# Running counts for top-k slot selection and MoE expert positions: cross-window prefix moved from VectorE to TensorE accumulation

A Trainium2 kernel in raw Bass, reviewed for correctness before it was run.

## The reference

~~~python
import numpy as np
import jax
import jax.numpy as jnp
def _softmax(x, axis=-1):
    return jax.nn.softmax(x, axis=axis)
def _gelu(x):
    return jax.nn.gelu(x, approximate=True)
def _silu(x):
    return jax.nn.silu(x)
def _sigmoid(x):
    return jax.nn.sigmoid(x)
def _layernorm(x, axis=-1, eps=1e-05):
    m = jnp.mean(x, axis=axis, keepdims=True)
    v = jnp.var(x, axis=axis, keepdims=True)
    return (x - m) / jnp.sqrt(v + eps)
def _scatter_add(tgt, idx, src, axis=0):
    return tgt.at[idx].add(src)
def _segment_sum(src, seg, n):
    return jax.ops.segment_sum(src, seg, n)
kernel_name = 'mk_sandwich_d1_jaxref_r8_66b27e'
def setup_inputs(seed: int=0):
    np.random.seed(seed)
    _w = jnp.asarray
    def _L0_attn_setup():
        import jax, jax.numpy as jnp
        import numpy as np
        H = 16
        HD = 64
        W = 128
        G = 32
        EPS = 1e-06
        NEG = -1e+30
        key = jax.random.key(seed)
        ks = jax.random.split(key, 7)
        B, S, D = (1, 1024, 128)
        inner = H * HD
        s = 0.02
        return {'x': jax.random.normal(ks[0], (B, S, D), jnp.float32), 'norm_w': jnp.ones((D,), jnp.float32), 'w_q': jax.random.normal(ks[1], (D, inner), jnp.float32) * s, 'w_k': jax.random.normal(ks[2], (D, inner), jnp.float32) * s, 'w_v': jax.random.normal(ks[3], (D, inner), jnp.float32) * s, 'w_out': jax.random.normal(ks[4], (inner, D), jnp.float32) * s, 'scorer_w': jax.random.normal(ks[5], (D, 1), jnp.float32) * s, 'scorer_b': jnp.zeros((1,), jnp.float32)}
    _L0_attn_in = _L0_attn_setup()
    def _L0_ffn_setup():
        import jax, jax.numpy as jnp
        import numpy as np
        NUM_EXPERTS = 8
        CAPACITY = 80
        key = jax.random.key(seed)
        ks = jax.random.split(key, 5)
        D, E, F = (128, NUM_EXPERTS, 512)
        inputs = jax.random.normal(ks[0], (2, 256, D), dtype=jnp.float32)
        gate_w = jax.random.normal(ks[1], (D, E), dtype=jnp.float32) * 0.02
        gate_b = jnp.zeros((E,), dtype=jnp.float32)
        w1 = jax.random.normal(ks[2], (E, D, F), dtype=jnp.float32) * 0.02
        b1 = jnp.zeros((E, F), dtype=jnp.float32)
        w2 = jax.random.normal(ks[3], (E, F, D), dtype=jnp.float32) * 0.02
        b2 = jnp.zeros((E, D), dtype=jnp.float32)
        return {'inputs': inputs, 'gate_w': gate_w, 'gate_b': gate_b, 'w1': w1, 'b1': b1, 'w2': w2, 'b2': b2}
    _L0_ffn_in = _L0_ffn_setup()
    _d = {'L0_attn_x': _L0_attn_in['x'], 'L0_attn_norm_w': _L0_attn_in['norm_w'], 'L0_attn_w_q': _L0_attn_in['w_q'], 'L0_attn_w_k': _L0_attn_in['w_k'], 'L0_attn_w_v': _L0_attn_in['w_v'], 'L0_attn_w_out': _L0_attn_in['w_out'], 'L0_attn_scorer_w': _L0_attn_in['scorer_w'], 'L0_attn_scorer_b': _L0_attn_in['scorer_b'], 'L0_ffn_gate_w': _L0_ffn_in['gate_w'], 'L0_ffn_gate_b': _L0_ffn_in['gate_b'], 'L0_ffn_w1': _L0_ffn_in['w1'], 'L0_ffn_b1': _L0_ffn_in['b1'], 'L0_ffn_w2': _L0_ffn_in['w2'], 'L0_ffn_b2': _L0_ffn_in['b2']}
    _x0 = _d['L0_attn_x']
    _d['L0_attn_x'] = jax.random.normal(jax.random.fold_in(jax.random.key(seed), 1), (1, 2048, 128), dtype=_x0.dtype)
    del _x0
    return _d
def reference(L0_attn_x, L0_attn_norm_w, L0_attn_w_q, L0_attn_w_k, L0_attn_w_v, L0_attn_w_out, L0_attn_scorer_w, L0_attn_scorer_b, L0_ffn_gate_w, L0_ffn_gate_b, L0_ffn_w1, L0_ffn_b1, L0_ffn_w2, L0_ffn_b2):
    def _L0_attn_ref(x, norm_w, w_q, w_k, w_v, w_out, scorer_w, scorer_b):
        import jax, jax.numpy as jnp
        import numpy as np
        H = 16
        HD = 64
        W = 128
        G = 32
        EPS = 1e-06
        NEG = -1e+30
        B, S, D = x.shape
        h = x * jax.lax.rsqrt(jnp.mean(x * x, axis=-1, keepdims=True) + EPS) * norm_w
        def proj(w):
            return jnp.einsum('bsd,de->bse', h, w).reshape(B, S, H, HD).transpose(0, 2, 1, 3)
        q, k, v = (proj(w_q), proj(w_k), proj(w_v))
        scale = HD ** (-0.5)
        nW = S // W
        qw = q.reshape(B, H, nW, W, HD)
        kw = k.reshape(B, H, nW, W, HD)
        vw = v.reshape(B, H, nW, W, HD)
        ll = jnp.einsum('bhnqd,bhnkd->bhnqk', qw, kw) * scale
        cm = jnp.tril(jnp.ones((W, W), bool))
        ll = jnp.where(cm, ll, NEG).reshape(B, H, S, W)
        scores = (jnp.einsum('bsd,do->bso', h, scorer_w) + scorer_b)[..., 0]
        _, idx = jax.lax.top_k(scores, G)
        kg = jnp.take_along_axis(k, idx[:, None, :, None], axis=2)
        vg = jnp.take_along_axis(v, idx[:, None, :, None], axis=2)
        lg = jnp.einsum('bhsd,bhgd->bhsg', q, kg) * scale
        pos = jnp.arange(S)
        gmask = idx[:, None, None, :] <= pos[None, None, :, None]
        lg = jnp.where(gmask, lg, NEG)
        attn = jax.nn.softmax(jnp.concatenate([ll, lg], axis=-1), axis=-1)
        a_loc = attn[..., :W].reshape(B, H, nW, W, W)
        o = jnp.einsum('bhnqk,bhnkd->bhnqd', a_loc, vw).reshape(B, H, S, HD)
        o = o + jnp.einsum('bhsg,bhgd->bhsd', attn[..., W:], vg)
        o = o.transpose(0, 2, 1, 3).reshape(B, S, H * HD)
        return x + jnp.einsum('bse,ed->bsd', o, w_out)
    def _L0_ffn_ref(inputs, gate_w, gate_b, w1, b1, w2, b2):
        import jax, jax.numpy as jnp
        import numpy as np
        NUM_EXPERTS = 8
        CAPACITY = 80
        D = inputs.shape[-1]
        tokens = inputs.reshape(-1, D)
        logits = tokens @ gate_w + gate_b
        probs = jax.nn.softmax(logits, axis=-1)
        expert_idx = jnp.argmax(probs, axis=-1)
        mask1 = jax.nn.one_hot(expert_idx, NUM_EXPERTS, dtype=jnp.float32)
        pos = jnp.sum(jnp.cumsum(mask1, axis=0) * mask1, axis=-1) - 1.0
        pos = pos.astype(jnp.int32)
        keep = (pos < CAPACITY).astype(jnp.float32)
        gate_prob = jnp.sum(probs * mask1, axis=-1)
        pos_oh = jax.nn.one_hot(pos, CAPACITY, dtype=jnp.float32)
        sec_mask = mask1[:, :, None] * pos_oh[:, None, :] * keep[:, None, None]
        combine_weights = sec_mask * gate_prob[:, None, None]
        dispatch = jnp.einsum('nec,nd->ecd', sec_mask, tokens)
        h = jax.nn.gelu(jnp.einsum('ecd,edf->ecf', dispatch, w1) + b1[:, None, :])
        expert_out = jnp.einsum('ecf,efd->ecd', h, w2) + b2[:, None, :]
        out = jnp.einsum('nec,ecd->nd', combine_weights, expert_out)
        return out.reshape(inputs.shape)
    x = L0_attn_x
    x = x + _layernorm(_L0_attn_ref(_layernorm(x, axis=-1), L0_attn_norm_w, L0_attn_w_q, L0_attn_w_k, L0_attn_w_v, L0_attn_w_out, L0_attn_scorer_w, L0_attn_scorer_b), axis=-1)
    x = x + _layernorm(_L0_ffn_ref(_layernorm(x, axis=-1), L0_ffn_gate_w, L0_ffn_gate_b, L0_ffn_w1, L0_ffn_b1, L0_ffn_w2, L0_ffn_b2), axis=-1)
    return x
_drawn_inputs = setup_inputs
def setup_inputs(seed=0):
    import zlib
    import numpy as np
    out = dict(_drawn_inputs(seed))
    spreads = {'L0_attn_norm_w': (1.0, 0.2),
     'L0_ffn_gate_b': (0.0, 0.1),
     'L0_ffn_b1': (0.0, 0.1),
     'L0_ffn_b2': (0.0, 0.1)}
    factors = {'L0_attn_w_q': 3.087, 'L0_attn_w_k': 3.775}
    for name, (base, spread) in spreads.items():
        noise = np.random.default_rng([zlib.crc32(name.encode()), seed]).standard_normal(out[name].shape)
        drawn = base * np.exp(spread * noise) if base else spread * noise
        out[name] = jnp.asarray(drawn.astype(out[name].dtype))
    for name, factor in factors.items():
        out[name] = (out[name] * factor).astype(out[name].dtype)
    return out
~~~

## The kernel before

This version passed the check below.

Parts that the change does not touch are left out, as marked.

~~~python
from contextlib import ExitStack
import concourse.bass as bass
from concourse import mybir
def build(nc, x, norm_w, w_q, w_k, w_v, w_out, scorer_w, scorer_b, gate_w, gate_b, w1, b1, w2, b2, out):
    f32, f16, u32 = mybir.dt.float32, mybir.dt.float16, mybir.dt.uint32
    ALU, ACT, AX = mybir.AluOpType, mybir.ActivationFunctionType, mybir.AxisListType
    RED = bass.bass_isa.ReduceOp
    P = 128
    S, D = x.shape[1], x.shape[2]
    INNER = w_q.shape[1]
    HD = 64
    H = INNER // HD
    NW = S // P
    G = 32
    K1 = P + G
    CH = INNER // P
    GRP = 4
    NG = H // GRP
    E, F = w1.shape[0], w1.shape[2]
    CAP = 80
    SLOTS = E * CAP
    FC = F // P
    NEG = -2e38
    RMS_EPS, LN_EPS = 1e-6, 1e-5
    WS = 16.0
    EXPONENT = 0x7F800000
    ctx = ExitStack()
    with ctx:
        def sb(name, shape, dt=f32):
            return ctx.enter_context(nc.sbuf_tensor(name, shape, dt))
        def sem(name):
            return ctx.enter_context(nc.semaphore(name))
        X = sb("X", [P, NW, D])
        XN = sb("XN", [P, NW, D])
        GF = sb("GF", [P, NW, D])
        GH, GL = sb("GH", [P, NW, D], f16), sb("GL", [P, NW, D], f16)
        GTH, GTL = sb("GTH", [P, NW, K1], f16), sb("GTL", [P, NW, K1], f16)
        WB = sb("WB", [P, 5 * INNER])
        WF = [WB[:, i * INNER:(i + 1) * INNER] for i in range(4)]
        WPH, WPL = sb("WPH", [P, 4 * INNER], f16), sb("WPL", [P, 4 * INNER], f16)
        MH, ML = (t[:, 0:H * P].rearrange("p (h n) -> p h n", n=P) for t in (WPH, WPL))
        WVH, WVL = (t[:, 2 * INNER:3 * INNER] for t in (WPH, WPL))
        WOH, WOL = (t[:, 3 * INNER:4 * INNER] for t in (WPH, WPL))
# ... lines 44 to 49 left out
        ident = sb("ident", [P, P])
        upper = sb("upper", [P, P], f16)
        ones = sb("ones", [P, P], f16)
        mask = sb("mask", [P, K1])
        iota_g = sb("iota_g", [P, G])
        iota_s = sb("iota_s", [P, SLOTS], f16)
        ntok = sb("ntok", [P, NW])
        rev_e, base_e = sb("rev_e", [P, E]), sb("base_e", [P, E])
# ... lines 58 to 63 left out
        mv = sb("mv", [P, NW, 2])
        vtmp, rstd, rms, std = (sb(n, [P, NW]) for n in ("vtmp", "rstd", "rms", "std"))
        wmax, wred, wpow, winv, wsc = (sb(n, [P, 4]) for n in ("wmax", "wred", "wpow", "winv", "wsc"))
        msc, cneg = sb("msc", [P, 1]), sb("cneg", [P, 1])
        gs, vg_eps, nb_g, nb_x = (sb(n, [P, NW]) for n in ("gs", "vg_eps", "nb_g", "nb_x"))
        cy, ch = sb("cy", [P, 1]), sb("ch", [P, 1])
        w1max2 = sb("w1max2", [P, 2])
        w1max, w1red, w1pow, w1sc = (sb(n, [P, 1]) for n in ("w1max", "w1red", "w1pow", "w1sc"))
        scol = sb("scol", [P, NW])
        srow, t16 = sb("srow", [NW, P]), sb("t16", [NW, G])
        tmax = sb("tmax", [P, 8])
        gteq = sb("gteq", [P, NW, 2])
        gteq16, gtex16 = sb("gteq16", [P, NW, 2], f16), sb("gtex16", [P, NW, 2], f16)
        PAD = 64
        pfa, pfb = sb("pfa", [P, PAD + NW * E]), sb("pfb", [P, PAD + NW * E])
        tot16, ngt, need = sb("tot16", [P, 1], f16), sb("ngt", [P, 1]), sb("need", [P, 1])
        keq, kslot, gslot = (sb(n, [P, NW]) for n in ("keq", "kslot", "gslot"))
        OH = sb("OH", [P, NW, G], f16)
        gi_c, ntok16 = sb("gi_c", [P, G]), sb("ntok16", [P, NW], f16)
        GM = sb("GM", [P, NW, G])
        HGH, HGL = sb("HGH", [P, 4, G], f16), sb("HGL", [P, 4, G], f16)
        AH, AL = sb("AH", [P, H, P], f16), sb("AL", [P, H, P], f16)
        WQT, WKT = (t[:].rearrange("p h n -> p (h n)").bitcast(f32) for t in (AH, AL))
        VF = sb("VF", [P, INNER])
        VH, VL = sb("VH", [P, INNER], f16), sb("VL", [P, INNER], f16)
        VGH, VGL = sb("VGH", [P, NG, GRP * HD], f16), sb("VGL", [P, NG, GRP * HD], f16)
        SM, PR = sb("SM", [P, 2, GRP, K1]), sb("PR", [P, 2, GRP, K1])
        SM_flat = SM[:].rearrange("p a h k -> p (a h k)")
        tall = SM_flat[:, 0:NW * G]
        mn, ssum, rinv = (sb(n, [P, 2, GRP]) for n in ("mn", "ssum", "rinv"))
        PG = sb("PG", [P, GRP, G])
        PTH, PTL = sb("PTH", [P, 2, GRP, P], f16), sb("PTL", [P, 2, GRP, P], f16)
        PGH, PGL = sb("PGH", [P, 2, P], f16), sb("PGL", [P, 2, P], f16)
        OS = sb("OS", [P, INNER])
        OTH, OTL = sb("OTH", [P, CH, P], f16), sb("OTL", [P, CH, P], f16)
        R = sb("R", [P, D])
        ra = sb("ra", [P, D])
        X1 = sb("X1", [P, NW, D])
        s1, m1, v1, r1 = sb("s1", [P, 6]), sb("m1", [P, 2]), sb("v1", [P, 1]), sb("r1", [P, 1])
        s2, m2, v2, r2 = sb("s2", [P, 6]), sb("m2", [P, 2]), sb("v2", [P, 1]), sb("r2", [P, 1])
        T, TH, TL = GF, GH, GL
        TT = X[:].rearrange("p w d -> p (w d)")
        L, L2, Lm = sb("L", [P, NW, E]), sb("L2", [P, NW, E]), sb("Lm", [P, NW, E])
        lmax, rv, esum, gp, gp2 = (sb(n, [P, NW]) for n in ("lmax", "rv", "esum", "gp", "gp2"))
        M16, MX16 = sb("M16", [P, NW, E], f16), sb("MX16", [P, NW, E], f16)
        pos, ebase, kept, slot1, slotv, gix = (sb(n, [P, NW]) for n in ("pos", "ebase", "kept", "slot1", "slotv", "gix"))
        gidx = sb("gidx", [P, NW], u32)
        SEC = WB[:].bitcast(f16).rearrange("p (w s) -> p w s", s=SLOTS)
        DTH, DTL = sb("DTH", [P, SLOTS], f16), sb("DTL", [P, SLOTS], f16)
        HA = SM_flat[:, 0:2 * FC * CAP].rearrange("p (a s) -> p a s", a=2)
        HS = sb("HS", [P, E, FC, CAP])
        EO = PR[:].rearrange("p a h k -> p (a h k)")[0:CAP, 0:E * (D + 2)].rearrange("p (e d) -> p e d", d=D + 2)
        st_e = sb("st_e", [CAP, E, 6])
        Y = sb("Y", [P, NW, D + 2])
        OUT = XN
        ps = [ctx.enter_context(nc.psum_tensor(f"ps{i}", [P, 512], f32)) for i in range(8)]
        SB_, PJ = [ps[0], ps[1]], [ps[2], ps[3]]
        PTG, OB, MISC = ps[5], ps[6], ps[7]
        PT, PTB = ps[4], [ps[4], ps[7]]
        YB = OB[:, GRP * HD:GRP * HD + D]
        MB = [ps[0], ps[1], ps[4], ps[5]]
        def product_at(h):
            return h % 2 * (H // 2) + h // 2
        def product(h):
            i = product_at(h)
            return MB[i // 4][:, (i % 4) * P:(i % 4 + 1) * P]
        BANKS = (0, 2, 1, 3)
        def heads_in(t, i):
            h = [h for h in range(H) if product_at(h) // 4 == i]
            return t[:, h[0]:h[-1] + 1:2, :]
        top_dram = nc.dram_tensor("top_scratch", [NW, G], f32, kind="Internal").ap()
        eo_dram = nc.dram_tensor("expert_scratch", [SLOTS + 1, D + 2], f32, kind="Internal").ap()
# ... lines 136 to 143 left out
        dve_chain, pool_chain, act_chain = sem("dve_chain"), sem("pool_chain"), sem("act_chain")
        (c_scol, c_srow, c_t16, c_sel, c_cum, c_ngt, c_tot, c_oh, c_hg, c_hgs, c_gir, c_gk, c_wt, c_wts,
         c_mm, c_wn, c_g2, c_nbg, c_nbx, c_xn, c_ws, c_wvoh, c_wvol, c_w1max, c_w1red, c_w1sc, c_vg, c_vgh, c_vgl, c_b1) = map(
            sem, ("c_scol", "c_srow", "c_t16", "c_sel", "c_cum", "c_ngt", "c_tot", "c_oh", "c_hg", "c_hgs",
                  "c_gir", "c_gk", "c_wt", "c_wts", "c_mm", "c_wn", "c_g2", "c_nbg",
                  "c_nbx", "c_xn", "c_ws", "c_wvoh", "c_wvol", "c_w1max", "c_w1red", "c_w1sc", "c_vg", "c_vgh", "c_vgl", "c_b1"))
# ... lines 150 to 164 left out
        XL = 4
        LO, HI = slice(0, NW // 2), slice(NW // 2, NW)
        FIRST = ["a0", "a1", "a2", "a3", "v0"]
        STEP = [["a0", "v1"], ["oT1", "a1"], ["a2", "v0"], ["a3", "oT0"]]
# ... lines 169 to 196 left out
        def later(w, j, k):
            w, j = (w, j + k) if j + k < NG else (w + 1, j + k - NG)
            return None if isinstance(w, int) and w == NW else (w, j)
        def at_start(w, j):
            return isinstance(w, int) and w == 0 and j < 2
        with nc.Block() as block:
            @block.sync
# ... lines 204 to 227 left out
            def _(pool):
                g = nc.gpsimd
                g.memset(mhalf[:], -0.5)
                g.memset(ident[:], 0.0)
                g.memset(upper[:], 1.0)
                g.memset(ones[:], 1.0)
                g.memset(mask[:, 0:P], 0.0)
                g.memset(zero_row[:], 0.0)
                g.memset(epscol[:], LN_EPS)
                g.memset(VGH[:], 0.0)
                g.memset(VGL[:], 0.0)
                g.memset(half_of[:], 1.0)
                g.memset(pfa[:], 0.0)
                g.memset(pfb[:], 0.0)
                g.iota(iota_g[:], pattern=[[1, G]], base=1, channel_multiplier=0, allow_small_or_imprecise_dtypes=True)
                g.iota(iota_s[:], pattern=[[1, SLOTS]], base=0, channel_multiplier=0,
                       allow_small_or_imprecise_dtypes=True)
                g.iota(ntok[:], pattern=[[P, NW]], base=0, channel_multiplier=1, allow_small_or_imprecise_dtypes=True)
                g.iota(rev_e[:], pattern=[[-1, E]], base=E, channel_multiplier=0, allow_small_or_imprecise_dtypes=True)
                g.iota(base_e[:], pattern=[[CAP, E]], base=0, channel_multiplier=0,
                       allow_small_or_imprecise_dtypes=True).then_inc(pool_chain, 1)
                pool.wait_ge(pool_chain, 1)
                g.affine_select(out=ident[:], in_=ident[:], compare_op=ALU.not_equal, fill=1.0, base=0,
                                pattern=[[-1, P]], channel_multiplier=1)
                g.affine_select(out=upper[:], in_=upper[:], compare_op=ALU.is_ge, fill=0.0, base=0,
                                pattern=[[1, P]], channel_multiplier=-1)
                g.affine_select(out=mask[:, 0:P], in_=mask[:, 0:P], compare_op=ALU.is_ge, fill=NEG, base=0,
# ... lines 255 to 259 left out
                g.dma_start(eo_dram[SLOTS:SLOTS + 1, :], zero_row[:]).then_inc(zrow_out, 16)
                for i, (src, dst, c) in enumerate(((vg_eps, gs, HI), (vg_eps, gs, LO), (vtmp, rstd, slice(0, NW)))):
                    pool.wait_ge(c_stat, 1)
                    g.tensor_tensor(dst[:, c], src[:, c], mhalf[:, c], ALU.pow).then_inc(c_rstd, 1)
                    if i == 1:
                        pool.wait_ge(c_wmax, 1)
# ... lines 266 to 271 left out
                def ln_pow(n, var, vt, r):
                    pool.wait_ge(var_ready, n)
                    g.tensor_tensor(vt[:], var[:, 1:2], epscol[:], ALU.add).then_inc(eps_added, 1)
                    pool.wait_ge(eps_added, n)
                    g.tensor_tensor(r[:], vt[:], mhalf[:, 0:1], ALU.pow).then_inc(ln_rstd, 1)
                def split_v(half, unit, readers, splits_before):
                    v_s = slice(half * 512, (half + 1) * 512)
                    pool.wait_ge(unit_hi, unit + 1)
                    if readers is not None:
                        pool.wait_ge(pv_done, readers)
                        pool.wait_ge(v_split, splits_before)
                    g.tensor_tensor(idle_q[:], mhalf[:, 0:1], mhalf[:, 0:1], ALU.add)
                    g.tensor_scalar(VH[:, v_s], VF[:, v_s], 1.0, None, ALU.mult).then_inc(v_head, 1)
                    pool.wait_ge(v_head, splits_before + 1)
                    g.tensor_tensor(VL[:, v_s], VF[:, v_s], VH[:, v_s], ALU.subtract).then_inc(v_split, 1)
                def body(w, first=False, last=False):
                    split_v(1, unit_no("v1", w), None if first else w * 4, w * 2 + 1)
                    if not first:
# ... lines 290 to 294 left out
                def add_x(w):
                    pool.wait_ge(ra_ready, w)
                    g.tensor_tensor(X1[:, w - 1, :], ra[:], X[:, w - 1, :], ALU.add).then_inc(x1_ready, 1)
                split_v(0, 4, None, 0)
                body(0, first=True)
# ... lines 300 to 322 left out
            def _(act):
# ... lines 324 to 361 left out
                for i, hi in ((2, WVH), (3, WOH)):
                    a_.activation(WF[i], WF[i], ACT.Copy, scale=wsc[:, i:i + 1]).then_inc(c_ws, 1)
                    act.wait_ge(c_ws, i - 1)
                    a_.activation(hi, WF[i], ACT.Copy).then_inc(c_wvoh, 1)
                def head_of(unit, dst, bank):
                    act.wait_ge(unit_done, unit + 1)
                    a_.activation(dst, bank[:], ACT.Copy).then_inc(unit_hi, 1)
                def dest(name):
                    half = int(name[-1])
# ... lines 371 to 399 left out
                def take_pg(w, j):
# ... lines 401 to 403 left out
                    a_.activation(PG[:], PR[:, j % 2, :, P:K1], ACT.Copy).then_inc(pg_ready, 1)
                def body(w, first=False):
                    for j in range(NG):
                        p = j % 2
# ... lines 408 to 467 left out
            def _(dve):
# ... lines 469 to 482 left out
                link(v.tensor_scalar(vtmp[:], mv[:, :, 1], LN_EPS, None, ALU.add))
                v.scalar_tensor_tensor(vg_eps[:], vtmp[:], RMS_EPS, mv[:, :, 1], ALU.mult, ALU.add).then_inc(c_stat, 1)
                dve.wait_ge(ld_nw, 16)
                link(v.tensor_reduce(nwabs[:], nwcol[:], AX.X, ALU.max, apply_absolute_value=True))
# ... lines 487 to 515 left out
                link(last)
                v.tensor_scalar(scol[:], scol[:], sbcol[:], None, ALU.add).then_inc(c_scol, 1)
                rests_of_gt(2)
                rests_of_gt(3)
# ... lines 520 to 530 left out
                dve.wait_ge(c_srow, 1)
                link(v.tensor_copy(srow[:], MISC[0:NW, 0:P]))
                for r in range(G // 8):
                    link(v.max(t16[:, 8 * r:8 * r + 8], srow[:]))
                    if r < G // 8 - 1:
                        link(v.match_replace(srow[:], t16[:, 8 * r:8 * r + 8], srow[:], -3e38))
                dve.sem_inc(c_t16, 1)
                def rest_of(unit, dst, hi, bank):
                    dve.wait_ge(unit_hi, unit + 1)
                    v.tensor_tensor(dst, bank[:], hi, ALU.subtract).then_inc(unit_lo, 1)
                def parts(name):
                    half = int(name[-1])
                    return [t[:, half * 4:(half + 1) * 4, :].rearrange("p c n -> p (c n)") for t in
                            {"a": (AL, AH), "o": (OTL, OTH)}[name[0]]]
                for n, i in enumerate(BANKS):
                    dve.wait_ge(c_wh, n + 1)
                    v.scalar_tensor_tensor(heads_in(ML, i), MB[i][:].rearrange("p (h n) -> p h n", n=P), msc[:],
                                           heads_in(MH, i), ALU.mult, ALU.subtract).then_inc(c_wl, 1)
                dve.wait_ge(c_rstd, 3)
                v.scalar_tensor_tensor(nb_x[:], mv[:, :, 0], -1.0, rstd[:], ALU.mult, ALU.mult).then_inc(c_nbx, 1)
                dve.wait_ge(top_in, 16)
                for r in range(G // 8):
                    link(v.max(tmax[:], tall[:]))
                    if r < G // 8 - 1:
                        link(v.match_replace(tall[:], tmax[:], tall[:], -3e38))
                        rest_of(r, *parts(FIRST[r]), PJ[r % 2])
                v.tensor_scalar(gteq[:, :, 0], scol[:], tmax[:, 7:8], None, ALU.is_gt)
                link(v.tensor_scalar(gteq[:, :, 1], scol[:], tmax[:, 7:8], None, ALU.is_equal))
                dve.wait_ge(c_pool, 1)
                def window_prefix(src, n):
                    a, b = pfa, pfb
                    link(v.tensor_copy(a[:, PAD:PAD + NW * n], src))
                    k = n
                    while k < NW * n:
                        link(v.tensor_tensor(b[:, PAD:PAD + NW * n], a[:, PAD:PAD + NW * n],
                                             a[:, PAD - k:PAD + NW * n - k], ALU.add))
                        a, b = b, a
                        k *= 2
                    return a
                pf = window_prefix(gteq[:].rearrange("p w e -> p (w e)"), 2)
                v.tensor_copy(gteq16[:], gteq[:])
                v.tensor_copy(tot16[:], pf[:, PAD + 2 * NW - 2:PAD + 2 * NW - 1])
                v.tensor_copy(gtex16[:].rearrange("p w e -> p (w e)"), pf[:, PAD - 2:PAD + 2 * NW - 2]).then_inc(c_sel, 1)
                rest_of(3, *parts(FIRST[3]), PJ[1])
                dve.wait_ge(c_cum, 1)
                cum = MISC[:, 128:128 + 2 * NW].rearrange("p (w e) -> p w e", e=2)
                link(v.tensor_copy(ngt[:], MISC[:, 192:193]))
                link(v.tensor_scalar(need[:], ngt[:], -1.0, float(G), ALU.mult, ALU.add))
                link(v.tensor_scalar(keq[:], cum[:, :, 1], need[:], None, ALU.is_le))
                link(v.tensor_tensor(keq[:], keq[:], gteq[:, :, 1], ALU.mult))
                link(v.tensor_scalar(kslot[:], cum[:, :, 1], ngt[:], None, ALU.add))
                link(v.tensor_tensor(kslot[:], kslot[:], keq[:], ALU.mult))
                link(v.tensor_tensor(gslot[:], cum[:, :, 0], gteq[:, :, 0], ALU.mult))
                link(v.tensor_tensor(gslot[:], gslot[:], kslot[:], ALU.add))
                v.tensor_copy(ntok16[:], ntok[:])
                link(v.tensor_tensor(OH[:], gslot[:].unsqueeze(2).broadcast_to([P, NW, G]),
                                     iota_g[:].unsqueeze(1).broadcast_to([P, NW, G]), ALU.is_equal))
                dve.sem_inc(c_oh, 1)
                dve.wait_ge(c_gir, 1)
                link(v.tensor_copy(gi_c[:], MISC[:, 256:256 + G]))
                link(v.tensor_tensor(GM[:], gi_c[:].unsqueeze(1).broadcast_to([P, NW, G]),
                                     ntok[:].unsqueeze(2).broadcast_to([P, NW, G]), ALU.is_gt))
# ... lines 593 to 596 left out
                dve.wait_ge(c_hgs, 1)
                for src, dst in ((HGH, GTH), (HGL, GTL)):
                    last = v.tensor_copy(dst[:, :, P:K1], src[:, 0:1, :].broadcast_to([P, NW, G]))
                last.then_inc(c_gk, 1)
                dve.wait_ge(c_vgh, 1)
                for half in range(2):
                    for i in range(GRP):
                        src = PT if half == 0 else OB
                        dst = (slice(i * G, (i + 1) * G), slice(half * 2, half * 2 + 2), slice(i * HD, (i + 1) * HD))
                        last = v.tensor_tensor(
                            VGL[dst], src[i * G:(i + 1) * G, :].rearrange("p (j i d) -> p j i d", j=2, i=GRP)[:, :, i, :],
                            VGH[dst], ALU.subtract)
                last.then_inc(c_vgl, 1)
                dve.wait_ge(c_xn, 1)
                dve.wait_ge(c_b1, 1)
                v.tensor_copy(b1c[:], MISC[:, 448:448 + E * FC]).then_inc(y_read, 1)
                def maxima(w, j):
                    if j == 0:
# ... lines 615 to 664 left out
                def take_t(w):
                    dve.wait_ge(ln_rstd, w * 2)
                    dve.wait_ge(var_ready, w * 2)
                    v.tensor_scalar(T[:, w - 1, :], X1[:, w - 1, :], m2[:, 0:1], r2[:], ALU.subtract, ALU.mult
                                    ).then_inc(t_ready, 1)
                def body(w, first=False):
                    for j in range(NG):
                        ahead = later(w, j, 2)
# ... lines 673 to 700 left out
                invert(0, 0)
                body(0, first=True)
                with dve.Fori(1, NW - 2, 2) as w:
                    body(w)
# ... lines 705 to 708 left out
                dve.wait_ge(ld_moe, 32)
                v.tensor_reduce(w1max2[:, 0:1], w1_sb[:, 0:E // 2], AX.XY, ALU.max, apply_absolute_value=True)
                take_r(NW)
                take_ra(NW)
                take_x1(NW)
                take_t(NW)
                link(v.tensor_reduce(w1max2[:, 1:2], w1_sb[:, E // 2:E], AX.XY, ALU.max, apply_absolute_value=True))
                v.tensor_reduce(w1max[:], w1max2[:], AX.X, ALU.max).then_inc(c_w1max, 1)
                dve.wait_ge(lg_done, 1)
                link(v.tensor_tensor(L[:], MISC[:, 0:NW * E].rearrange("p (w e) -> p w e", e=E),
                                     gb_sb[:].unsqueeze(1).broadcast_to([P, NW, E]), ALU.add))
                link(v.tensor_reduce(lmax[:], L[:], AX.X, ALU.max))
                lmax_b = lmax[:].unsqueeze(2).broadcast_to([P, NW, E])
                v.tensor_tensor(Lm[:], L[:], lmax_b, ALU.subtract).then_inc(lm_ready, 1)
                link(v.tensor_tensor(L[:], L[:], lmax_b, ALU.is_equal))
                link(v.tensor_tensor(L[:], L[:], rev_e[:].unsqueeze(1).broadcast_to([P, NW, E]), ALU.mult))
                link(v.tensor_reduce(rv[:], L[:], AX.X, ALU.max))
                link(v.tensor_tensor(L[:], L[:], rv[:].unsqueeze(2).broadcast_to([P, NW, E]), ALU.is_equal))
                link(v.memset(pfa[:, 0:PAD], 0.0))
                pf = window_prefix(L[:].rearrange("p w e -> p (w e)"), E)
                v.tensor_copy(M16[:], L[:])
                v.tensor_copy(MX16[:].rearrange("p w e -> p (w e)"), pf[:, PAD - E:PAD + NW * E - E]).then_inc(m_ready, 1)
                dve.wait_ge(c_w1red, 1)
                link(v.tensor_scalar(w1red[:], w1red[:], 1e-30, None, ALU.max))
                link(v.tensor_scalar(w1pow[:].bitcast(u32), w1red[:].bitcast(u32), EXPONENT, None, ALU.bitwise_and))
                link(v.reciprocal(w1sc[:], w1pow[:]))
                v.tensor_scalar(ch[:], w1pow[:], 1 / WS, None, ALU.mult)
                v.tensor_scalar(w1sc[:], w1sc[:], WS, None, ALU.mult).then_inc(c_w1sc, 1)
                dve.wait_ge(le_ready, 1)
                link(v.tensor_reduce(esum[:], L2[:], AX.X, ALU.add))
                v.reciprocal(gp[:], esum[:])
                link(v.tensor_tensor(L2[:], L[:], base_e[:].unsqueeze(1).broadcast_to([P, NW, E]), ALU.mult))
                link(v.tensor_reduce(ebase[:], L2[:], AX.X, ALU.add))
                dve.wait_ge(mcum, 1)
                link(v.tensor_tensor(L[:], MISC[:, 128:128 + NW * E].rearrange("p (w e) -> p w e", e=E), L[:], ALU.mult))
                link(v.tensor_reduce(pos[:], L[:], AX.X, ALU.add))
                v.tensor_scalar(kept[:], pos[:], float(CAP), None, ALU.is_le)
                link(v.tensor_tensor(slot1[:], pos[:], ebase[:], ALU.add))
                link(v.tensor_tensor(slot1[:], slot1[:], kept[:], ALU.mult))
                link(v.tensor_scalar(slotv[:], slot1[:], -1.0, None, ALU.add))
                for w in range(NW):
                    v.tensor_scalar(SEC[:, w, :], iota_s[:], slotv[:, w:w + 1], None, ALU.is_equal).then_inc(sec_ready, 1)
                link(v.tensor_scalar(gix[:], kept[:], -float(SLOTS + 1), float(SLOTS + 1), ALU.mult, ALU.add))
                link(v.tensor_tensor(gix[:], gix[:], slotv[:], ALU.add))
                v.tensor_copy(gidx[:], gix[:]).then_inc(idx_ready, 1)
                for i in range(4):
# ... lines 755 to 763 left out
                def bias_out(e):
                    dve.wait_ge(e_done, e + 1)
                    link(v.tensor_tensor(EO[:, e, 0:D], ps[6 + e % 2][0:CAP, 0:D], b2b[0:CAP, e, :], ALU.add))
                    dve.sem_inc(eo_sb, 1)
                    link(v.bn_stats(st_e[:, e, :], EO[:, e, 0:D]))
                    v.bn_aggr(EO[:, e, D:D + 2], st_e[:, e, :]).then_inc(eo_rows, 1)
                for e in range(E):
# ... lines 771 to 773 left out
                    v.scalar_tensor_tensor(HA[:, e % 2, :].rearrange("p (c s) -> p c s", s=CAP),
                                           ps[2 + e % 4][:, 0:FC * CAP].rearrange("p (c s) -> p c s", s=CAP), ch[:],
                                           b1c[:, e * FC:(e + 1) * FC].unsqueeze(2).broadcast_to([P, FC, CAP]),
                                           ALU.mult, ALU.add).then_inc(h_sum, 1)
                    if e >= 1:
                        bias_out(e - 1)
                bias_out(E - 1)
                link(v.tensor_tensor(gp2[:], gp[:], gp[:], ALU.mult))
                for i in range(NW // XL):
                    c = slice(i * XL, (i + 1) * XL)
                    dve.wait_ge(gathered[i], 16 * XL)
                    link(v.tensor_tensor(vtmp[:, c], Y[:, c, D + 1], gp2[:, c], ALU.mult))
                    v.tensor_scalar(vtmp[:, c], vtmp[:, c], LN_EPS, None, ALU.add).then_inc(fin_var, 1)
                    dve.wait_ge(fin_std, i + 1)
                    link(v.reciprocal(rstd[:, c], std[:, c]))
                    link(v.tensor_tensor(rms[:, c], rstd[:, c], rstd[:, c], ALU.mult))
                    v.tensor_tensor(rstd[:, c], rstd[:, c], gp[:, c], ALU.mult)
                    link(v.tensor_tensor(rms[:, c], rms[:, c], vtmp[:, c], ALU.mult))
                    link(v.tensor_scalar(rms[:, c], rms[:, c], -0.5, 1.5, ALU.mult, ALU.add))
                    link(v.tensor_tensor(rms[:, c], rms[:, c], rstd[:, c], ALU.mult))
                    for w in range(i * XL, (i + 1) * XL):
                        last = v.tensor_scalar(OUT[:, w, :], Y[:, w, 0:D], Y[:, w, D:D + 1], rms[:, w:w + 1],
                                               ALU.subtract, ALU.mult)
                    link(last)
                    v.tensor_tensor(OUT[:, c, :], OUT[:, c, :], X1[:, c, :], ALU.add).then_inc(fin_add, 1)
            @block.tensor
            def _(pe):
                mm, tr = nc.tensor.matmul, nc.tensor.transpose
                def three(dst, lh, ll, rh, rl, start, stop):
                    mm(dst, lh, rh, start=start, stop=False)
                    mm(dst, lh, rl, start=False, stop=False)
                    return mm(dst, ll, rh, start=False, stop=stop)
                pe.wait_ge(c_pool, 1)
                for i in range(4):
                    if i % 2 == 0:
                        pe.wait_ge(c_wn, i // 2 + 1)
                    for k in range(4):
                        c = (i % 2) * 4 + k
                        last = tr(MB[i][:, k * P:(k + 1) * P], WF[i // 2][:, c * P:(c + 1) * P], ident[:])
                    last.then_inc(c_wt, 1)
                def turn_g(i):
                    if i >= 2:
                        pe.wait_ge(c_gtl, i - 1)
                    for k in range(4):
                        last = tr(PJ[i % 2][:, k * P:(k + 1) * P], GF[:, 4 * i + k, :], ident[:])
                    last.then_inc(c_gt, 1)
                def products(heads):
                    for h in heads:
                        rows, cols = slice((h % 2) * HD, (h % 2 + 1) * HD), slice(h // 2 * P, (h // 2 + 1) * P)
                        last = mm(product(h), WQT[rows, cols], WKT[rows, cols], start=True, stop=True)
                        if h % 8 >= 6:
                            last.then_inc(c_mm, 1)
# ... lines 826 to 833 left out
                pe.wait_ge(c_scol, 1)
                tr(MISC[0:NW, 0:P], scol[:], ident[:]).then_inc(c_srow, 1)
                products(range(H // 2, H))
                def weight_unit(name, w, bank):
                    k = int(name[-1])
                    gh, gl = GTH[:, w, 0:P], GTL[:, w, 0:P]
                    if name[0] == "v":
                        f = slice(k * 512, (k + 1) * 512)
                        last = three(bank[:], gh, gl, WVH[:, f], WVL[:, f], True, True)
                    else:
                        for c in range(4):
                            h = 4 * k + c
                            last = three(bank[:, c * P:(c + 1) * P], MH[:, h, :], ML[:, h, :], gh, gl, True, True)
                    last.then_inc(unit_done, 1)
                pe.wait_ge(c_wl, 4)
                pe.wait_ge(c_gtl, 4)
                for i, name in enumerate(FIRST):
                    if name[0] == "v":
                        pe.wait_ge(c_wvol, 1)
                    if i >= 2:
                        wait_bank(pe, name, -1)
                    weight_unit(name, 0, PJ[i % 2])
                pe.wait_ge(c_sel, 1)
                mm(MISC[:, 128:128 + 2 * NW], upper[:], gteq16[:].rearrange("p w e -> p (w e)"), start=True, stop=False)
                mm(MISC[:, 128:128 + 2 * NW], ones[:], gtex16[:].rearrange("p w e -> p (w e)"), start=False, stop=True)
                mm(MISC[:, 192:193], ones[:], tot16[:], start=True, stop=True).then_inc(c_cum, 1)
                pe.wait_ge(c_oh, 1)
                for w in range(NW):
                    last = mm(MISC[:, 256:256 + G], ntok16[:, w:w + 1].broadcast_to([P, P]), OH[:, w, :],
                              start=(w == 0), stop=(w == NW - 1))
                last.then_inc(c_gir, 1)
                pe.wait_ge(c_gl, 1)
                for part, src in ((0, GH), (G, GL)):
                    for w in range(NW):
                        last = mm(PT[:, part:part + G], src[:, w, :], OH[:, w, :], start=(w == 0), stop=(w == NW - 1))
                last.then_inc(c_hg, 1)
                pe.wait_ge(c_hgs, 1)
                hgh, hgl = (t[:].rearrange("p a g -> p (a g)") for t in (HGH, HGL))
                for half, bank in enumerate((PT, OB)):
                    f = slice(half * 512, (half + 1) * 512)
                    last = three(bank[:], hgh, hgl, WVH[:, f], WVL[:, f], True, True)
                last.then_inc(c_vg, 1)
                pe.wait_ge(ld_small, 16 * 7)
                tr(MISC[:, 448:448 + E * FC], b1r[:], ident[0:E * FC, 0:E * FC]).then_inc(c_b1, 1)
                pe.wait_ge(c_gk, 1)
                pe.wait_ge(c_vgl, 1)
                pe.wait_ge(c_wvol, 2)
                def scores(w, j, made):
# ... lines 882 to 884 left out
                    for a in range(2):
                        for b in range(2):
                            h = GRP * j + 2 * a + b
                            last = three(SB_[a][:, b * K1:(b + 1) * K1], AH[:, h, :], AL[:, h, :], GTH[:, w, :], GTL[:, w, :],
                                         True, True)
                        last.then_inc(scores_done, 1)
                def turn_probs(w, j):
# ... lines 892 to 926 left out
                def project(w):
# ... lines 928 to 932 left out
                    last.then_inc(y_done, 1)
                def body(w, first=False):
                    for j in range(NG):
                        n = later(w, j, 2)
# ... lines 937 to 956 left out
                turn_probs(0, 0)
                body(0, first=True)
                with pe.Fori(1, NW - 2, 2) as w:
                    body(w)
# ... lines 961 to 967 left out
                def logits(i):
                    pe.wait_ge(tt_sb, i + 1)
                    for w in range(i * NW // 4, (i + 1) * NW // 4):
                        last = mm(MISC[:, w * E:(w + 1) * E], TT[:, w * P:(w + 1) * P], gw_sb[:], start=True, stop=True)
                    if i == 3:
                        last.then_inc(lg_done, 1)
# ... lines 974 to 976 left out
                values(NW - 1, NG - 1)
                wait_bank(pe, "oT1", NW)
                turn_o("oT1", NW)
                pe.wait_ge(pt_lo, 4 * NW)
                logits(0)
                logits(1)
                project(NW)
                turn_t(2)
                logits(2)
                turn_t(3)
                logits(3)
                pe.wait_ge(m_ready, 1)
                me = MISC[:, 128:128 + NW * E]
                mm(me, upper[:], M16[:].rearrange("p w e -> p (w e)"), start=True, stop=False)
                mm(me, ones[:], MX16[:].rearrange("p w e -> p (w e)"), start=False, stop=True).then_inc(mcum, 1)
                pe.wait_ge(tt_sb, 4)
                for w in range(NW):
                    pe.wait_ge(sec_ready, w + 1)
                    pe.wait_ge(tl_ready, w // 4 + 1)
                    for src in (TH, TL):
                        a, b = (w == 0 and src is TH), (w == NW - 1 and src is TL)
                        mm(ps[0][:], src[:, w, :], SEC[:, w, 0:512], start=a, stop=b)
                        last = mm(ps[1][:, 0:SLOTS - 512], src[:, w, :], SEC[:, w, 512:SLOTS], start=a, stop=b)
                last.then_inc(disp_done, 1)
                pe.wait_ge(dt_lo, 2)
                def down(e):
                    pe.wait_ge(h_act, e + 1)
                    if e >= 2:
                        pe.wait_ge(eo_sb, e - 1)
                    for c in range(FC):
                        last = mm(ps[6 + e % 2][0:CAP, 0:D], HS[:, e, c, :], w2_sb[:, e, c, :], start=(c == 0), stop=(c == FC - 1))
                    last.then_inc(e_done, 1)
                for e in range(E):
# ... lines 1010 to 1013 left out
                    for c in range(FC):
                        f = slice(c * P, (c + 1) * P)
                        last = three(ps[2 + e % 4][:, c * CAP:(c + 1) * CAP], W1H[:, e, f], W1L[:, e, f],
                                     DTH[:, s], DTL[:, s], True, True)
                    last.then_inc(h_done, 1)
                    if e >= 2:
# ... lines 1020 to 1022 left out
_INS = ['L0_attn_x', 'L0_attn_norm_w', 'L0_attn_w_q', 'L0_attn_w_k', 'L0_attn_w_v', 'L0_attn_w_out',
        'L0_attn_scorer_w', 'L0_attn_scorer_b', 'L0_ffn_gate_w', 'L0_ffn_gate_b', 'L0_ffn_w1', 'L0_ffn_b1',
        'L0_ffn_w2', 'L0_ffn_b2']
def kernel(**inputs):
# ... lines 1027 to 1029 left out
    from concourse.bass_utils import run_bass_kernel_spmd as _run
    nc = _bacc.Bacc("TRN2", target_bir_lowering=False, num_devices=1)
    arrays, args = {}, []
    for name in _INS:
        a = _np.ascontiguousarray(inputs[name])
        arrays[f"in_{name}"] = a
        args.append(nc.dram_tensor(f"in_{name}", a.shape, _mybir.dt.from_np(a.dtype), kind="ExternalInput").ap())
    shape = inputs['L0_attn_x'].shape
    args.append(nc.dram_tensor("out_0", shape, _mybir.dt.float32, kind="ExternalOutput").ap())
# ... lines 1039 to 1042 left out
~~~

## The change

The kernel needs an inclusive running count over 2048 tokens twice: once to place the top-32 tokens in slots, once to give each token its position within its expert. The earlier version built an exclusive prefix over the 16 windows on VectorE with a chain of linked shifted adds in `pfa`/`pfb`, then fed it to a second matmul. The new `running_count` keeps the triangular matmul and adds the earlier windows by accumulating fifteen all-ones matmuls into the same PSUM columns, each reading the unshifted flags and writing further right. This removes the serial VectorE chain, four SBUF buffers and their memsets; one short `tensor_reduce` supplies the total that the prefix used to give.

~~~diff
--- before.py
+++ after.py
@@ -72,12 +72,10 @@
         scol = sb("scol", [P, NW])
         srow, t16 = sb("srow", [NW, P]), sb("t16", [NW, G])
         tmax = sb("tmax", [P, 8])
         gteq = sb("gteq", [P, NW, 2])
-        gteq16, gtex16 = sb("gteq16", [P, NW, 2], f16), sb("gtex16", [P, NW, 2], f16)
-        PAD = 64
-        pfa, pfb = sb("pfa", [P, PAD + NW * E]), sb("pfb", [P, PAD + NW * E])
-        tot16, ngt, need = sb("tot16", [P, 1], f16), sb("ngt", [P, 1]), sb("need", [P, 1])
+        gteq16 = sb("gteq16", [P, NW, 2], f16)
+        tot16, tot, ngt, need = sb("tot16", [P, 1], f16), sb("tot", [P, 1]), sb("ngt", [P, 1]), sb("need", [P, 1])
         keq, kslot, gslot = (sb(n, [P, NW]) for n in ("keq", "kslot", "gslot"))
         OH = sb("OH", [P, NW, G], f16)
         gi_c, ntok16 = sb("gi_c", [P, G]), sb("ntok16", [P, NW], f16)
         GM = sb("GM", [P, NW, G])
@@ -104,9 +102,9 @@
         T, TH, TL = GF, GH, GL
         TT = X[:].rearrange("p w d -> p (w d)")
         L, L2, Lm = sb("L", [P, NW, E]), sb("L2", [P, NW, E]), sb("Lm", [P, NW, E])
         lmax, rv, esum, gp, gp2 = (sb(n, [P, NW]) for n in ("lmax", "rv", "esum", "gp", "gp2"))
-        M16, MX16 = sb("M16", [P, NW, E], f16), sb("MX16", [P, NW, E], f16)
+        M16 = sb("M16", [P, NW, E], f16)
         pos, ebase, kept, slot1, slotv, gix = (sb(n, [P, NW]) for n in ("pos", "ebase", "kept", "slot1", "slotv", "gix"))
         gidx = sb("gidx", [P, NW], u32)
         SEC = WB[:].bitcast(f16).rearrange("p (w s) -> p w s", s=SLOTS)
         DTH, DTL = sb("DTH", [P, SLOTS], f16), sb("DTL", [P, SLOTS], f16)
@@ -236,10 +234,8 @@
                 g.memset(epscol[:], LN_EPS)
                 g.memset(VGH[:], 0.0)
                 g.memset(VGL[:], 0.0)
                 g.memset(half_of[:], 1.0)
-                g.memset(pfa[:], 0.0)
-                g.memset(pfb[:], 0.0)
                 g.iota(iota_g[:], pattern=[[1, G]], base=1, channel_multiplier=0, allow_small_or_imprecise_dtypes=True)
                 g.iota(iota_s[:], pattern=[[1, SLOTS]], base=0, channel_multiplier=0,
                        allow_small_or_imprecise_dtypes=True)
                 g.iota(ntok[:], pattern=[[P, NW]], base=0, channel_multiplier=1, allow_small_or_imprecise_dtypes=True)
@@ -556,22 +552,11 @@
                         rest_of(r, *parts(FIRST[r]), PJ[r % 2])
                 v.tensor_scalar(gteq[:, :, 0], scol[:], tmax[:, 7:8], None, ALU.is_gt)
                 link(v.tensor_scalar(gteq[:, :, 1], scol[:], tmax[:, 7:8], None, ALU.is_equal))
                 dve.wait_ge(c_pool, 1)
-                def window_prefix(src, n):
-                    a, b = pfa, pfb
-                    link(v.tensor_copy(a[:, PAD:PAD + NW * n], src))
-                    k = n
-                    while k < NW * n:
-                        link(v.tensor_tensor(b[:, PAD:PAD + NW * n], a[:, PAD:PAD + NW * n],
-                                             a[:, PAD - k:PAD + NW * n - k], ALU.add))
-                        a, b = b, a
-                        k *= 2
-                    return a
-                pf = window_prefix(gteq[:].rearrange("p w e -> p (w e)"), 2)
-                v.tensor_copy(gteq16[:], gteq[:])
-                v.tensor_copy(tot16[:], pf[:, PAD + 2 * NW - 2:PAD + 2 * NW - 1])
-                v.tensor_copy(gtex16[:].rearrange("p w e -> p (w e)"), pf[:, PAD - 2:PAD + 2 * NW - 2]).then_inc(c_sel, 1)
+                v.tensor_reduce(tot[:], gteq[:, :, 0], AX.X, ALU.add)
+                link(v.tensor_copy(gteq16[:], gteq[:]))
+                v.tensor_copy(tot16[:], tot[:]).then_inc(c_sel, 1)
                 rest_of(3, *parts(FIRST[3]), PJ[1])
                 dve.wait_ge(c_cum, 1)
                 cum = MISC[:, 128:128 + 2 * NW].rearrange("p (w e) -> p w e", e=2)
                 link(v.tensor_copy(ngt[:], MISC[:, 192:193]))
@@ -723,12 +708,9 @@
                 link(v.tensor_tensor(L[:], L[:], lmax_b, ALU.is_equal))
                 link(v.tensor_tensor(L[:], L[:], rev_e[:].unsqueeze(1).broadcast_to([P, NW, E]), ALU.mult))
                 link(v.tensor_reduce(rv[:], L[:], AX.X, ALU.max))
                 link(v.tensor_tensor(L[:], L[:], rv[:].unsqueeze(2).broadcast_to([P, NW, E]), ALU.is_equal))
-                link(v.memset(pfa[:, 0:PAD], 0.0))
-                pf = window_prefix(L[:].rearrange("p w e -> p (w e)"), E)
-                v.tensor_copy(M16[:], L[:])
-                v.tensor_copy(MX16[:].rearrange("p w e -> p (w e)"), pf[:, PAD - E:PAD + NW * E - E]).then_inc(m_ready, 1)
+                v.tensor_copy(M16[:], L[:]).then_inc(m_ready, 1)
                 dve.wait_ge(c_w1red, 1)
                 link(v.tensor_scalar(w1red[:], w1red[:], 1e-30, None, ALU.max))
                 link(v.tensor_scalar(w1pow[:].bitcast(u32), w1red[:].bitcast(u32), EXPONENT, None, ALU.bitwise_and))
                 link(v.reciprocal(w1sc[:], w1pow[:]))
@@ -802,8 +784,13 @@
                 def three(dst, lh, ll, rh, rl, start, stop):
                     mm(dst, lh, rh, start=start, stop=False)
                     mm(dst, lh, rl, start=False, stop=False)
                     return mm(dst, ll, rh, start=False, stop=stop)
+                def running_count(dst, src, n):
+                    mm(dst, upper[:], src, start=True, stop=False)
+                    for k in range(1, NW):
+                        last = mm(dst[:, k * n:NW * n], ones[:], src[:, 0:(NW - k) * n], start=False, stop=(k == NW - 1))
+                    return last
                 pe.wait_ge(c_pool, 1)
                 for i in range(4):
                     if i % 2 == 0:
                         pe.wait_ge(c_wn, i // 2 + 1)
@@ -853,10 +840,9 @@
                     if i >= 2:
                         wait_bank(pe, name, -1)
                     weight_unit(name, 0, PJ[i % 2])
                 pe.wait_ge(c_sel, 1)
-                mm(MISC[:, 128:128 + 2 * NW], upper[:], gteq16[:].rearrange("p w e -> p (w e)"), start=True, stop=False)
-                mm(MISC[:, 128:128 + 2 * NW], ones[:], gtex16[:].rearrange("p w e -> p (w e)"), start=False, stop=True)
+                running_count(MISC[:, 128:128 + 2 * NW], gteq16[:].rearrange("p w e -> p (w e)"), 2)
                 mm(MISC[:, 192:193], ones[:], tot16[:], start=True, stop=True).then_inc(c_cum, 1)
                 pe.wait_ge(c_oh, 1)
                 for w in range(NW):
                     last = mm(MISC[:, 256:256 + G], ntok16[:, w:w + 1].broadcast_to([P, P]), OH[:, w, :],
@@ -985,11 +971,9 @@
                 logits(2)
                 turn_t(3)
                 logits(3)
                 pe.wait_ge(m_ready, 1)
-                me = MISC[:, 128:128 + NW * E]
-                mm(me, upper[:], M16[:].rearrange("p w e -> p (w e)"), start=True, stop=False)
-                mm(me, ones[:], MX16[:].rearrange("p w e -> p (w e)"), start=False, stop=True).then_inc(mcum, 1)
+                running_count(MISC[:, 128:128 + NW * E], M16[:].rearrange("p w e -> p (w e)"), E).then_inc(mcum, 1)
                 pe.wait_ge(tt_sb, 4)
                 for w in range(NW):
                     pe.wait_ge(sec_ready, w + 1)
                     pe.wait_ge(tl_ready, w // 4 + 1)
~~~

## The check

The check is the build for the chip, then a run in the instruction-level simulator with its race detector on. The run must end, and the outputs must be finite and agree with the reference within bounds. The ways it can end:

A. it passes
B. a data race: two accesses to the same memory (SBUF, PSUM or DRAM) that nothing orders, a PSUM bank conflict among them
C. a semaphore race: a wait that different increments can meet, or an increment or clear that is not ordered with a wait and can change what the wait sees
D. deadlock or hang: instructions wait on each other for ever, whether the build finds the cycle, the simulator stops, or the run times out
E. NaN or inf turns up in an output or on the way
F. wrong values: finite, but they differ from the reference by more than the check allows
G. a read of memory that was never written or still holds another tile's data, or an access out of bounds
H. the build refuses the kernel: no space, an operand or instruction that the hardware rules do not allow, or a check of the builder such as low-precision accumulation
I. the chip stops the program with an error

## The review, before the run

**Arithmetic of `running_count`.** Here NW = 16. The first matmul, `mm(dst, upper[:], src, start=True, stop=False)`, covers all columns (32 for n = 2, 128 for n = 8). `upper` is 1 where column >= partition, so it gives the inclusive count inside each window. Trip k writes `dst[:, k * n:NW * n]` from `src[:, 0:(NW - k) * n]`; both are (16 - k)·n wide. Window w therefore receives windows w-1 to 0, one each for k = 1..w, and nothing for k > w. At k = 15 the slice is the last n columns from the first n. The count equals the old `upper`/`gtex16` and `upper`/`MX16` pair.

**PSUM written bits.** The `start=True` matmul writes every column that is later accumulated, so all later `start=False` matmuls find their bits set and add. No other matmul in that bank comes between, because PE issues the sequence in order. The next start in the bank, `mm(MISC[:, 192:193], ones[:], tot16[:], start=True, stop=True)`, follows the whole sequence and clears bits only, not the sums.

**Least trusted place: `stop`.** Only k = 15 carries `stop=True`, and it covers just the last n columns. Columns of windows 0 to 14 never see a stop on their own range. The Trainium skill's PSUM page says the last-matmul flag behaves as a plain accumulate and has no observable effect. A checker that closes groups by column range would object; one that follows the written bits does not.

**Reads of the sums.** DVE reads `MISC[:, 128:...]` after `dve.wait_ge(c_cum, 1)` and `dve.wait_ge(mcum, 1)`. `c_cum` is on the total matmul, after all sixteen; `mcum` is on the returned `last`, which is k = 15. Each is incremented once and waited at 1.

**`tot` on VectorE.** `gteq` is linked before use. `v.tensor_reduce(tot[:], gteq[:, :, 0], AX.X, ALU.add)` is followed by `link(v.tensor_copy(gteq16[:], gteq[:]))`. That link comes on a later instruction of the same in-order engine, so it also covers `tot` before `v.tensor_copy(tot16[:], tot[:])`. The file already uses this pattern for the two halves of `gteq`. Accumulating into f32 `tot` and copying to f16 avoids a low-precision reduction. The value is at most 16 per partition and equals the old `pf` column `PAD + 2*NW - 2`.

**`c_sel` and `m_ready`.** Each is still incremented once, now on the `tot16` and `M16` copies. `gteq16` precedes the `c_sel` instruction, and the linked `L` precedes the `M16` copy. The later overwrite of `L` comes after many links. Removing the prefix links loses no edge used by another engine: `Lm` has `lm_ready`, and `rest_of` has `unit_lo`.

**Bank ps[7] against other engines.** The `srow` copy from MISC is linked before `c_sel`, and the logits read of `MISC[:, 0:NW * E]` is linked before `m_ready`. PE therefore does not write while DVE reads on those two paths. Later use of ps[7] by `down` follows the `sec_ready` waits, after DVE consumed the counts.

**Removed buffers.** `pfa`, `pfb`, `gtex16`, `MX16`, `PAD` and `window_prefix` have no reader left in the shown code. The Pool memsets went with them, and `pool_chain` still hangs on the last iota. `upper` and `ones` are ready through `pe.wait_ge(c_pool, 1)`. DVE keeps its own `c_pool` wait for `ntok` and `iota_g`.

**Numerics.** The operands are 0/1 in f16, and counts up to 2048 accumulate in fp32, so they are exact.

**Shapes and space.** Slicing an AP or a rearranged AP already occurs with `WF[i // 2][:, ...]` and `SM_flat[:, ...]`. The narrowest new matmul has 2 columns, while a 1-column one already existed. SBUF use falls.

**Deadlock.** PE waits for `m_ready`, DVE for `lg_done`, which PE posts earlier. There is no cycle.

Chances: A 90%, B 2%, C 1%, D 1%, E 0.5%, F 1.5%, G 1.5%, H 2%, I 0.5%.

Forecast: A

## The result

The version passed the check.

## Why

The version passed, as did the one before it. No run with a part left out is shown, so the reasons below come from the code.

**The shifted accumulation.** Trip k reads `src[:, 0:(NW - k) * n]` and writes `dst[:, k * n:NW * n]`. With NW = 16 both are (16 - k)·n columns wide. Window w starts with its triangular count from `upper` and receives window w - k once for each k from 1 to w. That gives the same inclusive count as the old pair with `gtex16` or `MX16`. Shifting the source instead of the destination would have added later windows to earlier ones, giving wrong slots and positions (not run).

**The written bits.** `mm(dst, upper[:], src, start=True, stop=False)` covers every column of `dst` before any adding matmul, so each later `start=False` matmul adds. `start=True` inside the loop would have cleared the bits of the whole bank on the quadrants written. On a chip, by the PSUM page's account of the bits, each trip would then have overwritten its columns instead of adding to them (not run).

**The total beside it.** `mm(MISC[:, 192:193], ones[:], tot16[:], start=True, stop=True)` is in the same bank and also clears bits, but not data. It is issued after trip 15, so no later matmul adds to the counts. Placed between two trips, it would on a chip, by the PSUM page's account of the bits, have made the next trip overwrite (not run).

**The stop flag.** Only trip 15 has `stop=True`, and it names only the last n columns. The passing run shows that the build and simulator accept a group whose other columns get no stop of their own.

**Publishing the counts.** `then_inc(c_cum, 1)` sits on the total, after all sixteen count matmuls. `running_count` returns the matmul of trip 15, which carries `mcum`. DVE waits for 1 on each before it reads MISC. Returning the first matmul would have let DVE read unfinished sums (not run).

**The new input on DVE.** `tot` is reduced, then `link(v.tensor_copy(gteq16[:], gteq[:]))` follows, then `tot16` reads `tot`. The code already used this form, an unlinked instruction followed by a linked one, for the two halves of `gteq`. The increment of `c_sel` is on the last copy, after both PE operands. A `tot` of at most 16 is exact in f16.

**The removed links.** The two `window_prefix` calls held five links each, the memset of `pfa` one more, and one link was added, so ten fewer links remain. `L` is linked before `M16` is copied. DVE's reads of MISC for `srow` and for the logits are linked before `c_sel` and `m_ready`, so PE's new writes to that bank still come after them.

The evidence does not settle whether the change saves time: it trades a DVE chain for extra matmuls, and no timing is shown. The body of `link` is among the lines left out, so how it orders DVE is taken from its uses and from the two passing runs.

## On a chip

The Trainium skill's PSUM page says that the chip does not guard the written-bit rules and reports no error for wrong sums, but by its account of the bits this sequence of one full-width start and later adds should sum correctly. No chip run is shown, so nothing here tests that, or the ordering that `link` gives on DVE, on silicon.

## The review in hindsight

The forecast was right. The deciding step worked the slices out by trip: "both are (16 - k)·n wide", with window w receiving "one each for k = 1..w". The written-bits paragraph completed it by placing the full-width start first and the total's start last.

The review gave least trust to the stop flag covering only the last n columns. It was right to single that out as a question for the checker and to keep it apart from the arithmetic; the pass shows that the checker accepts it.

The statement that the link on the `gteq16` copy "also covers `tot`" rests on the same pattern earlier in the code, since the body of `link` is left out. That is an inference, and the run agrees with it. No real flaw was found.

## What to carry to other kernels

When a prefix moves into PSUM accumulation, list for each trip which source columns reach which destination columns, and check that one start matmul covers every column that is added to later. Then look for any other start in the same bank: it clears bits for the whole bank on the quadrants it writes, so where those quadrants overlap the group's it must come before the group's start or after its last add. The group's own start does the same to any other group still open there. When a chain of linked instructions is removed, name for each remaining reader the link or semaphore that still orders it.
